# A change to a kernel

A Trainium2 kernel in Tile. Each change is traced through the code before it is run; then its result is given, and at the end why.

## The inputs

From the reference program:

~~~python
kernel_name = 'mk_pixart_resid_d2_seqx_r8_7837e1'
~~~

The reference program's inputs, by name, type and shape:

~~~text
x: float32 [16, 128, 128]
cond_1024: float32 [16, 128]
ctx_1024: float32 [16, 77, 128]
L0_xcond_attn1_wq: float32 [128, 1024]
L0_xcond_attn1_wk: float32 [128, 1024]
L0_xcond_attn1_wv: float32 [128, 1024]
L0_xcond_attn1_wo: float32 [1024, 128]
L0_xcond_attn1_bo: float32 [128]
L0_xcond_attn2_wq: float32 [128, 1024]
L0_xcond_attn2_wk: float32 [128, 1024]
L0_xcond_attn2_wv: float32 [128, 1024]
L0_xcond_attn2_wo: float32 [1024, 128]
L0_xcond_attn2_bo: float32 [128]
L0_xcond_ff_w1: float32 [128, 1024]
L0_xcond_ff_b1: float32 [1024]
L0_xcond_ff_w2: float32 [512, 128]
L0_xcond_ff_b2: float32 [128]
L0_xcond_norm1_w: float32 [128, 256]
L0_xcond_norm1_b: float32 [256]
L0_xcond_norm2_w: float32 [128, 256]
L0_xcond_norm2_b: float32 [256]
L0_xcond_norm3_w: float32 [128, 256]
L0_xcond_norm3_b: float32 [256]
L0_ffn_sg: float32 [352, 128]
L0_ffn_su: float32 [352, 128]
L0_ffn_sd: float32 [128, 352]
L0_ffn_rg: float32 [7, 352, 128]
L0_ffn_ru: float32 [7, 352, 128]
L0_ffn_rd: float32 [7, 128, 352]
L0_ffn_wr: float32 [7, 128]
L0_ffn_rb: float32 [7]
L1_xcond_q_mu: float32 [1, 1, 128]
L1_xcond_q_logsig: float32 [1, 1, 128]
L1_xcond_lnkv_g: float32 [128]
L1_xcond_lnkv_b: float32 [128]
L1_xcond_lnq_g: float32 [128]
L1_xcond_lnq_b: float32 [128]
L1_xcond_lnm_g: float32 [128]
L1_xcond_lnm_b: float32 [128]
L1_xcond_lnp_g: float32 [128]
L1_xcond_lnp_b: float32 [128]
L1_xcond_wk: float32 [128, 128]
L1_xcond_bk: float32 [128]
L1_xcond_wv: float32 [128, 128]
L1_xcond_bv: float32 [128]
L1_xcond_wq: float32 [128, 128]
L1_xcond_bq: float32 [128]
L1_xcond_wu: float32 [128, 128]
L1_xcond_bu: float32 [128]
L1_xcond_w1: float32 [128, 128]
L1_xcond_b1: float32 [128]
L1_xcond_w2: float32 [128, 128]
L1_xcond_b2: float32 [128]
L1_ffn_w_gate: float32 [128, 8]
L1_ffn_b_gate: float32 [8]
L1_ffn_W1: float32 [8, 128, 512]
L1_ffn_b1: float32 [8, 512]
L1_ffn_W2: float32 [8, 512, 128]
L1_ffn_b2: float32 [8, 128]
~~~

## The kernel

This version passes the check below.

~~~python
import math
from contextlib import ExitStack
import concourse.bass as bass
import concourse.tile as tile
from concourse import mybir
from concourse._compat import with_exitstack
from concourse.ap import dram_disjoint_views
from concourse.masks import make_identity
F32 = mybir.dt.float32
I32 = mybir.dt.int32
AF = mybir.ActivationFunctionType
ALU = mybir.AluOpType
AX = mybir.AxisListType
PSUM = bass.MemoryType.PSUM
P = 128
B = 16
D = 128
NC = 77
H = 16
DH = 64
EX0 = 8
I0 = 352
EX1 = 8
M1 = 512
T_SLOTS = 3
LN_EPS = 1e-5
PARTS = ((0, 12), (12, 4))
WBUFS = 5
WT = 1156
IP = 384
def n_tiles(pairs, ne):
    return (pairs + ne * (P - 1)) // P
C_NORM = 0
C_FFB1 = 6
C_LNKV, C_LNQ, C_LNM = 14, 16, 18
C_BK, C_BV, C_BQ, C_B1S = 20, 21, 22, 23
N_COLS = 24
(R_BO1, R_BO2, R_FFB2, R_QMU, R_QLS, R_LNPG, R_LNPB, R_BU, R_B2S) = range(9)
R_COND = 9
R_SMALL = 25
N_ROWS = 25 * 128 + 23
@with_exitstack
def pixart_kernel(
    ctx: ExitStack,
    tc: tile.TileContext,
    x: bass.AP,
    ctx_tok: bass.AP,
    ctx_feat: bass.AP,
    cond_t: bass.AP,
    cols: bass.AP,
    rows: bass.AP,
    norm_w: bass.AP,
    attn_w: bass.AP,
    glu_w: bass.AP,
    moe0_w: bass.AP,
    slot_w: bass.AP,
    moe1_w: bass.AP,
    gate_w: bass.AP,
    out: bass.AP,
):
    nc = tc.nc
    V, S, G, PE = nc.vector, nc.scalar, nc.gpsimd, nc.tensor
    const = ctx.enter_context(tc.tile_pool(name="const", bufs=1))
    sm = ctx.enter_context(tc.tile_pool(name="sm", bufs=6))
    zp = ctx.enter_context(tc.tile_pool(name="zp", bufs=2))
    att_ctx = ExitStack()
    r = const.tile([P, B, D], F32, name="r")
    cols_sb = const.tile([P, N_COLS], F32, name="cols_sb")
    condT = const.tile([P, B], F32, name="condT")
    brow = const.tile([P, 9, D], F32, name="brow")
    srow = const.tile([P, 23], F32, name="srow")
    gluw = const.tile([P, 12, D], F32, name="gluw")
    slotw = const.tile([P, 6, D], F32, name="slotw")
    gatew = const.tile([P, 15], F32, name="gatew")
    wsh = const.tile([P, 3 * IP], F32, name="wsh")
    ccond = const.tile([B, D], F32, name="ccond")
    xr = x.rearrange("b s d -> s b d")
    dma = nc.sync.dma_start
    class Attention:
        def __init__(self, nm, es, groups, ebufs):
            self.nm, self.groups, self.ebufs = nm, groups, ebufs
            self.sb = es.enter_context(tc.tile_pool(name=f"att{nm}", bufs=2, reuse_waits="tile"))
            cross = [gi for ph, gi in groups if ph == 1]
            self.c0, n = cross[0] * GB, len(cross) * GB
            self.ctxT = self.sb.tile([P, n * NC], F32, name=f"ctxT{nm}", bufs=1)
            self.ksize = max(P if ph == 0 else NC for ph, gi in groups)
            self.w = {}
        def load_ctx(self):
            dma(out=self.ctxT, in_=ctx_feat[:, self.c0 * NC :][:, : self.ctxT.shape[1]])
        def load_w(self, k):
            self.w[k] = self.sb.tile([P, 2048], F32, name=f"wa{self.nm}_{k}", bufs=1)
            dma(out=self.w[k], in_=attn_w[k])
    GB = 2
    GT = GB * P
    NA = PARTS[0][1] // GB
    att = Attention("a", att_ctx, [(0, gi) for gi in range(B // GB)] + [(1, gi) for gi in range(NA)], 4)
    x0 = att.sb.tile([P, B, D], F32, name="x0", bufs=1)
    def load_x(b, n):
        dma(out=x0[:, b : b + n, :], in_=xr[:, b : b + n, :])
    normw = att.sb.tile([P, 6, D], F32, name="normw", bufs=1)
    load_x(0, 2)
    dma(out=cols_sb, in_=cols)
    dma(out=condT, in_=cond_t)
    dma(out=normw, in_=norm_w.rearrange("p (k d) -> p k d", d=D))
    att.load_w(0)
    att.load_w(1)
    dma(out=brow, in_=rows[0, 0 : 9 * D].partition_broadcast(P).rearrange("p (k d) -> p k d", d=D))
    dma(out=srow, in_=rows[0, R_SMALL * D : N_ROWS].partition_broadcast(P))
    for b in range(2, B, 2):
        load_x(b, 2)
    att.load_ctx()
    att.load_w(2)
    att.load_w(3)
    dma(out=gluw, in_=glu_w.rearrange("p (k d) -> p k d", d=D))
    dma(out=gatew, in_=gate_w)
    dma(out=wsh, in_=moe0_w[0:P, :])
    dma(out=slotw, in_=slot_w.rearrange("p (k d) -> p k d", d=D))
    dma(out=ccond, in_=rows[0, R_COND * D : (R_COND + B) * D].rearrange("(b d) -> b d", d=D))
    att.psS = att_ctx.enter_context(tc.tile_pool(name="psS", bufs=2, space=PSUM))
    att.psT = att_ctx.enter_context(tc.tile_pool(name="psT", bufs=2, space=PSUM))
    att.psM = att_ctx.enter_context(tc.tile_pool(name="psM", bufs=2, space=PSUM))
    dram = ctx.enter_context(tc.tile_pool(name="dram", bufs=1, space=bass.MemoryType.DRAM))
    zero_sb = zp.tile([P, 4, D], F32, name="zero_sb", tag="z")
    G.memset(zero_sb, 0.0)
    def scratch(nm, nt):
        z = dram.tile([nt * P, D], F32, name=f"sorted_z{nm}")
        y = dram.tile([nt * P, D], F32, name=f"sorted_y{nm}")
        for j in range(0, nt, 4):
            n = min(4, nt - j)
            dma(out=z[j * P : (j + n) * P, :].rearrange("(k p) d -> p k d", p=P), in_=zero_sb[:, :n, :])
        return z, y
    ident = const.tile([P, P], F32, name="ident")
    make_identity(nc, ident)
    def col(i, p=P):
        return cols_sb[:p, i : i + 1]
    ada_sc = const.tile([P, 3, B], F32, name="ada_sc")
    ada_sh = const.tile([P, 3, B], F32, name="ada_sh")
    for k in range(3):
        pe = att.psM.tile([P, 2, B], F32, name=f"ada{k}", tag="mm")
        for j in range(2):
            PE.matmul(pe[:, j, :], lhsT=normw[:, 2 * k + j, :], rhs=condT, start=True, stop=True)
        V.tensor_scalar(ada_sc[:, k, :], pe[:, 0, :], col(C_NORM + 2 * k), 1.0, ALU.add, ALU.add)
        V.tensor_scalar(ada_sh[:, k, :], pe[:, 1, :], col(C_NORM + 2 * k + 1), None, ALU.add)
    mhalf = const.tile([P, 4], F32, name="mhalf")
    G.memset(mhalf, -0.5)
    def small(nm, tag, p, n, lane):
        return sm.tile([P, 4], F32, name=f"{tag}{nm}", tag=f"{tag}{lane}", bufs=2 if type(lane) is int else 6)[:p, :n]
    def rsqrt(v, p, n, nm, lane):
        y = small(nm, "y", p, n, lane)
        G.tensor_tensor(y, v, mhalf[:p, :n], ALU.pow)
        return y
    def ln_stats(src, p, n, nm, lane=""):
        st = sm.tile([P, 4, 6], F32, name=f"st{nm}", tag=f"st{lane}", bufs=2 if type(lane) is int else 6)[:p, :n, :]
        for i in range(n):
            V.bn_stats(st[:, i, :], src[:, i, :])
        me, qe, mo, qo = (st[:, :, k] for k in (1, 2, 4, 5))
        dm, mean, q = (small(nm, k, p, n, lane) for k in ("dm", "mv", "qq"))
        if type(lane) is int:
            G.tensor_tensor(mean, me, mo, ALU.add)
            G.tensor_scalar(mean, mean, -0.5, None, ALU.mult)
        V.tensor_tensor(dm, me, mo, ALU.subtract)
        V.scalar_tensor_tensor(q, qe, D * LN_EPS, qo, ALU.add, ALU.add)
        V.scalar_tensor_tensor(dm, dm, 0.25, dm, ALU.mult, ALU.mult)
        V.scalar_tensor_tensor(q, q, 1.0 / D, dm, ALU.mult, ALU.add)
        rs = rsqrt(q, p, n, nm, lane)
        if type(lane) is int:
            G.tensor_tensor(mean, mean, rs, ALU.mult)
            return rs, mean
        V.tensor_tensor(mean, me, mo, ALU.add)
        V.tensor_scalar(mean, mean, 0.5, None, ALU.mult)
        return rs, mean
    def normalize(dst, src, rs, mean, n):
        for i in range(n):
            V.tensor_scalar(
                dst[:, i, :], src[:, i, :], mean[:, i : i + 1], rs[:, i : i + 1], ALU.subtract, ALU.mult
            )
    def scale_shift(dst, src, rs, nmr, n):
        for i in range(n):
            V.tensor_scalar(dst[:, i, :], src[:, i, :], rs[:, i : i + 1], nmr[:, i : i + 1], ALU.mult, ALU.add)
    def normalize_on(dst, src, rs, nmr, n, k):
        scale_shift(dst, src, rs, nmr, k)
        for i in range(k, n):
            S.activation(dst[:, i, :], src[:, i, :], AF.Identity, bias=nmr[:, i : i + 1], scale=rs[:, i : i + 1])
    def transpose_n(z, p, n, t):
        for i in range(n):
            PE.transpose(t[:, i, :p], z[:, i, :], ident[:p, :p])
        return t
    def row_add(ap, k, n):
        G.tensor_tensor(ap, ap, brow[:, k, :].unsqueeze(1).to_broadcast([P, n, D]), ALU.add)
    def attn_query_key(A, ph, gi):
        b0 = gi * GB
        nm = f"{A.nm}{ph}_{gi}"
        rg = r[:, b0 : b0 + GB, :]
        z = zp.tile([P, 4, D], F32, name=f"za{nm}", tag="z")[:, :GB, :]
        if ph == 0:
            xg = x0[:, b0 : b0 + GB, :]
            rs, mean = ln_stats(xg, P, GB, f"i{nm}", A.lane)
            normalize(rg, xg, rs, mean, GB)
        rs, mean = ln_stats(rg, P, GB, f"j{nm}", A.lane)
        normalize(z, rg, rs, mean, GB)
        row_add(rg, R_BO1 if ph == 0 else R_BO2, GB)
        t = transpose_n(z, P, GB, A.bank("t", [P, 4, P], f"ta{nm}"))
        hT = zp.tile([P, 512], F32, name=f"ha{nm}", tag="h")[:, :GT]
        for i in range(GB):
            b = b0 + i
            S.activation(
                hT[:, i * P : (i + 1) * P], t[:, i, :], AF.Identity,
                bias=ada_sh[:, ph, b : b + 1], scale=ada_sc[:, ph, b : b + 1],
            )
        nk = P if ph == 0 else NC
        kvT = hT if ph == 0 else A.ctxT[:, (b0 - A.c0) * NC : (b0 - A.c0 + GB) * NC]
        wqk, wvo = A.w[2 * ph], A.w[2 * ph + 1]
        qT = A.sb.tile([P, 8, GT], F32, name=f"q{nm}", tag="q")
        kT = A.sb.tile([P, 8, GB * A.ksize], F32, name=f"k{nm}", tag="k")
        for dst, src, w0, n in ((qT, hT, 0, GT), (kT, kvT, 1024, GB * nk)):
            for c in range(0, 8, 2):
                pq = A.bank("mm", [P, 2, 256], f"pq{nm}_{w0}_{c}")
                for j in range(2):
                    w = w0 + (c + j) * P
                    PE.matmul(pq[:, j, :n], lhsT=wqk[:, w : w + P], rhs=src, start=True, stop=True)
                S.copy(dst[:, c : c + 2, :n], pq[:, :, :n])
        return dict(b0=b0, nk=nk, qT=qT, kT=kT, kvT=kvT, w=wvo, nm=nm)
    def attn_value(A, st, i):
        nk, nm = st["nk"], f"{st['nm']}_{i}"
        st["v", i] = v = A.sb.tile([P, H, DH], F32, name=f"v{nm}", tag="v", bufs=4)
        for hh in range(2):
            pv = A.bank("mm", [P, 8, DH], f"pv{nm}_{hh}")
            PE.matmul(
                pv[:nk].rearrange("p h d -> p (h d)"), lhsT=st["kvT"][:, i * nk : (i + 1) * nk],
                rhs=st["w"][:, hh * 512 : (hh + 1) * 512], start=True, stop=True,
            )
            S.copy(v[:nk, hh * 8 : (hh + 1) * 8, :], pv[:nk])
    def scores(A, st, i, hg):
        nk, nm = st["nk"], f"{st['nm']}_{i}_{hg}"
        pairs = A.scores(nm)
        for j in range(4):
            for par in range(2):
                h0, c = par * DH, 4 * hg + j
                PE.matmul(
                    pairs[par // (2 // len(pairs))][:, par % (2 // len(pairs)), j * nk : (j + 1) * nk],
                    lhsT=st["qT"][h0 : h0 + DH, c, i * P : (i + 1) * P],
                    rhs=st["kT"][h0 : h0 + DH, c, i * nk : (i + 1) * nk],
                    start=True, stop=True,
                )
        n = 2 // len(pairs)
        out = []
        for k, ps in enumerate(pairs):
            pv = ps[:, :, : 4 * nk].rearrange("p a (j k) -> p a j k", k=nk)
            mx = sm.tile([P, 2, 4], F32, name=f"mx{nm}_{k}", tag=f"mx{A.lane}")[:, :n]
            V.tensor_reduce(mx, pv, AX.X, ALU.max)
            e = A.sb.tile([P, n, 4, A.ksize], F32, name=f"e{nm}_{k}", tag="e", bufs=A.ebufs)[:, :, :, :nk]
            V.tensor_tensor(e, pv, mx.unsqueeze(3).to_broadcast([P, n, 4, nk]), ALU.subtract)
            S.activation(e, e, AF.Exp, scale=1.0 / math.sqrt(DH))
            ri = sm.tile([P, 2, 4], F32, name=f"ri{nm}_{k}", tag=f"ri{A.lane}")[:, :n]
            V.tensor_reduce(ri, e, AX.X, ALU.add)
            V.reciprocal(ri, ri)
            G.tensor_tensor(e, e, ri.unsqueeze(3).to_broadcast([P, n, 4, nk]), ALU.mult)
            out += [e[:, a] for a in range(n)]
        return out
    def attend_t(A, st, i, hg, e):
        nk, nm = st["nk"], f"{st['nm']}_{i}_{hg}"
        out = []
        for par in range(2):
            t = A.bank("t", [P, 4, P], f"te{nm}_{par}")
            for j in range(4):
                PE.transpose(t[:nk, j, :], e[par][:, j, :], ident)
            eT = A.sb.tile([P, 4, P], F32, name=f"eT{nm}_{par}", tag="eT", bufs=4)
            (S.copy if par == 0 else V.tensor_copy)(eT[:nk], t[:nk])
            out.append(eT)
        return out
    def attend_v(A, st, i, hg, eT, oT):
        nk = st["nk"]
        po = A.bank("mm", [P, 4, P], f"po{st['nm']}_{i}_{hg}")
        for j in range(4):
            for par in range(2):
                PE.matmul(
                    po[par * DH : (par + 1) * DH, j, :], lhsT=st["v", i][:nk, 8 * hg + 2 * j + par, :],
                    rhs=eT[par][:nk, j, :], start=True, stop=True,
                )
        (S.copy if hg == 0 else V.tensor_copy)(oT[:, 4 * hg : 4 * hg + 4, :], po)
    def attn_project(A, st, i, oT):
        b = st["b0"] + i
        y = A.bank("mm", [P, D], f"ya{st['nm']}_{i}")
        for c in range(8):
            PE.matmul(
                y, lhsT=oT[:, c, :], rhs=st["w"][:, 1024 + c * D : 1024 + (c + 1) * D],
                start=(c == 0), stop=(c == 7),
            )
        V.tensor_tensor(r[:, b, :], y, r[:, b, :], ALU.add)
    def attentions(A):
        groups = A.groups
        units = [(n, i) for n in range(len(groups)) for i in range(GB)]
        states = {}
        def prepare(n):
            if n < len(groups):
                states[n] = attn_query_key(A, *groups[n])
                for i in range(GB):
                    attn_value(A, states[n], i)
        prepare(0)
        e_next = [scores(A, states[0], 0, hg) for hg in range(2)]
        late = None
        for n, (g, i) in enumerate(units):
            st, e = states[g], e_next
            if i == 0:
                prepare(g + 1)
            if n + 1 < len(units):
                g1, i1 = units[n + 1]
                e_next = [scores(A, states[g1], i1, hg) for hg in range(2)]
            oT = A.sb.tile([P, 8, P], F32, name=f"oT{A.nm}{g}_{i}", tag="oT")
            eT = [attend_t(A, st, i, hg, e[hg]) for hg in range(2)]
            if late:
                attn_project(A, *late)
            for hg in range(2):
                attend_v(A, st, i, hg, eT[hg], oT)
            late = (st, i, oT)
            if n + 1 == len(units):
                attn_project(A, *late)
            yield
    def glu_prologue(g):
        rg = r[:, 4 * g : 4 * g + 4, :]
        rs, mean = ln_stats(rg, P, 4, f"gl{g}", "")
        z = zp.tile([P, 4, D], F32, name=f"zgl{g}", tag="z")
        normalize(z, rg, rs, mean, 4)
        xg = zp.tile([P, 4, D], F32, name=f"xg{g}", tag="x")
        dma(out=xg, in_=xr[:, 4 * g : 4 * g + 4, :])
        t = transpose_n(z, P, 4, lane(g, [P, 4, P], f"tgl{g}"))
        hT = zp.tile([P, 512], F32, name=f"hg{g}", tag="h")
        for i in range(4):
            b = 4 * g + i
            V.tensor_scalar(
                hT[:, i * P : (i + 1) * P], t[:, i, :], ada_sc[:, 2, b : b + 1], ada_sh[:, 2, b : b + 1],
                ALU.mult, ALU.add,
            )
        row_add(rg, R_FFB2, 4)
        G.tensor_tensor(rg, rg, xg, ALU.add)
        return hT
    def token_major(y, lhs, rhs, n):
        for t in range(4):
            for c in range(n):
                PE.matmul(
                    y[:, t, :], lhsT=lhs(c)[:, t * P : (t + 1) * P], rhs=rhs(c),
                    start=(c == 0), stop=(c == n - 1),
                )
    att.lane = ""
    att.bank = lambda tag, shape, nm: (att.psT if tag == "t" else att.psM).tile(shape, F32, name=nm, tag=tag)
    att.scores = lambda nm: [att.psS.tile([P, 2, 512], F32, name=f"s{nm}", tag="s")]
    for _ in attentions(att):
        pass
    att_ctx.close()
    pools = {}
    stage = ExitStack()
    def psum(es, nm, bufs):
        pools[nm] = es.enter_context(tc.tile_pool(name=f"ps{nm}{len(pools)}", bufs=bufs, space=PSUM, reuse_waits="tile"))
    psum(ctx, "x", 1)
    psum(stage, "wide", 2)
    psum(stage, "lane", 2)
    psum(stage, "b", 3)
    def lane(g, shape, nm):
        if "b" in pools:
            return pools["lane" if g < 3 else "b"].tile(shape, F32, name=nm, tag="t")
        return pools["lane"].tile(shape, F32, name=nm, tag=f"mm{g}")
    def wide(nm):
        return pools["wide"].tile([P, 512], F32, name=nm, tag="s")
    def result(shape, nm):
        return pools["x"].tile(shape, F32, name=nm, tag="x")
    ph = ctx.enter_context(tc.tile_pool(name="ph", bufs=2, reuse_waits="tile"))
    wt = ctx.enter_context(tc.tile_pool(name="wt", bufs=WBUFS, reuse_waits="tile"))
    rt = ctx.enter_context(tc.tile_pool(name="rt", bufs=1, reuse_waits="tile"))
    def glu_body(g, hT, bank, result):
        u = [ph.tile([P, 512], F32, name=f"u{g}_{c}", tag="act", bufs=5) for c in range(4)]
        for c in range(4):
            ps = {}
            for j in (1, 0):
                ps[j] = bank([P, 512], f"glu{g}_{c}_{j}")
                PE.matmul(ps[j], lhsT=gluw[:, 4 * j + c, :], rhs=hT, start=True, stop=True)
            ge = ph.tile([P, 512], F32, name=f"ge{g}_{c}", tag="gate")
            S.activation(ge, ps[1], AF.Gelu, bias=col(C_FFB1 + 4 + c))
            V.scalar_tensor_tensor(u[c], ps[0], col(C_FFB1 + c), ge, ALU.add, ALU.mult)
        y = result([P, 4, D], f"yg{g}")
        token_major(y, lambda c: u[c], lambda c: gluw[:, 8 + c, :], 4)
        rg = r[:, 4 * g : 4 * g + 4, :]
        V.tensor_tensor(rg, y, rg, ALU.add)
    def one_hot_max(lg, ne, nm, oh, lane):
        m = small(nm, "m", P, 4, lane)
        V.tensor_reduce(m, lg, AX.X, ALU.max)
        V.tensor_tensor(oh, lg, m.unsqueeze(2).to_broadcast([P, 4, ne]), ALU.is_equal)
        desc = srow[:, 23 - ne : 23].unsqueeze(1).to_broadcast([P, 4, ne])
        V.tensor_tensor(oh, oh, desc, ALU.mult)
        f = small(nm, "f", P, 4, lane)
        V.tensor_reduce(f, oh, AX.X, ALU.max)
        V.tensor_tensor(oh, oh, f.unsqueeze(2).to_broadcast([P, 4, ne]), ALU.is_equal)
        return m
    def router(i, zT, w0, ne, bias0, nm):
        pl = lane(i, [P, 4, 8], f"pl{nm}")
        for t in range(4):
            PE.matmul(pl[:, t, :ne], lhsT=zT[:, t * P : (t + 1) * P], rhs=gatew[:, w0 : w0 + ne], start=True, stop=True)
        lg = sm.tile([P, 4, 8], F32, name=f"lg{nm}", tag=f"lg{i}", bufs=1)[:, :, :ne]
        V.tensor_tensor(lg, pl[:, :, :ne], srow[:, bias0 : bias0 + ne].unsqueeze(1).to_broadcast([P, 4, ne]), ALU.add)
        return lg
    slots = rt.tile([P, B, D], F32, name="slots")
    before = rt.tile([P, P], F32, name="before")
    G.memset(before, 1.0)
    G.affine_select(
        out=before, in_=before, compare_op=ALU.is_gt, fill=0.0, base=0, pattern=[[1, P]], channel_multiplier=-1
    )
    ones = rt.tile([P, P], F32, name="ones")
    G.memset(ones, 1.0)
    NTM = n_tiles(2 * PARTS[0][1] * P, EX0 - 1)
    tile0 = rt.tile([P, NTM], F32, name="tile0")
    G.iota(tile0, pattern=[[P, NTM]], base=0, channel_multiplier=0, allow_small_or_imprecise_dtypes=True)
    w_issue = []
    class Routed:
        def __init__(self, kind, part, ne, nk, w, w0):
            self.nm = nm = f"{kind}{part}_"
            self.ws, self.then = [], None
            self.part, self.ne, self.nk, self.w, self.w0 = part, ne, nk, w, w0
            self.b0, self.nb = PARTS[part]
            nb = self.nb
            self.nt = n_tiles(nk * nb * P, ne)
            self.sz, self.sy = scratch(nm, self.nt)
            self.z = slots[:, self.b0 : self.b0 + nb, :]
            self.oh = self.tile([P, nk, nb, ne], "oh")
            self.any = self.tile([P, nb + 1, ne], "any")
            self.cum = self.tile([P, nb + 1, ne], "cum")
            self.wk = self.tile([P, nk, nb], "wk")
            V.memset(self.any[:, nb, :], 0.0)
            V.memset(self.cum[:, 0, :], 0.0)
        def tile(self, shape, tag, dt=F32):
            return rt.tile(shape, dt, name=f"{tag}{self.nm}", tag=f"{tag}{self.part}")
        def group(self, i):
            return slice(4 * i, 4 * i + 4)
        def normed(self, i, nm):
            g = self.b0 // 4 + i
            rg = r[:, 4 * g : 4 * g + 4, :]
            rs, mean = ln_stats(rg, P, 4, nm, g)
            z = self.z[:, self.group(i), :]
            scale_shift(z, rg, rs, mean, 4)
            t = transpose_n(z, P, 4, lane(g, [P, 4, P], f"t{nm}"))
            zT = rt.tile([P, 512], F32, name=f"zT{nm}", tag="zT", bufs=3)
            S.copy(zT, t.rearrange("p a b -> p (a b)"))
            return zT
        def count(self, i):
            for b in range(4 * i, 4 * i + 4):
                V.tensor_tensor(self.cum[:, b + 1, :], self.cum[:, b, :], self.any[:, b, :], ALU.add)
        def sort(self):
            nm, ne, nk, nt, nb = self.nm, self.ne, self.nk, self.nt, self.nb
            pr = lane(self.b0 // 4, [P, nb + 1, ne], f"rank{nm}")
            PE.matmul(pr, lhsT=before, rhs=self.any, start=True, stop=False)
            PE.matmul(pr, lhsT=ones, rhs=self.cum, start=False, stop=True)
            ci = rt.tile([P, ne], I32, name=f"ci{nm}", tag="ci")
            V.tensor_scalar(ci, pr[:, nb, :], float(P - 1), None, ALU.add)
            V.tensor_scalar(ci, ci, 7, 7, ALU.logical_shift_right, ALU.logical_shift_left)
            sc = [rt.tile([P, 16], F32, name=f"sc{nm}{k}", tag=f"sc{k}") for k in range(4)]
            for t in sc:
                V.memset(t[:, :8], 0.0)
            V.tensor_copy(sc[0][:, 8 : 8 + ne], ci)
            for k in range(3):
                V.tensor_tensor(
                    sc[k + 1][:, 8 : 8 + ne], sc[k][:, 8 : 8 + ne], sc[k][:, 8 - (1 << k) : 8 + ne - (1 << k)], ALU.add
                )
            ends, starts = sc[3][:, 8 : 8 + ne], sc[3][:, 7 : 7 + ne]
            past = rt.tile([P, NTM, 8], F32, name=f"past{nm}", tag="past")[:1, :nt, :ne]
            V.tensor_tensor(
                past, tile0[:1, :nt].unsqueeze(2).to_broadcast([1, nt, ne]),
                ends[:1].unsqueeze(1).to_broadcast([1, nt, ne]), ALU.is_ge,
            )
            te = rt.tile([1, NTM], F32, name=f"te{nm}", tag="te")[:, :nt]
            V.tensor_reduce(te, past, AX.X, ALU.add)
            self.row = self.tile([1, nt], "row", I32)
            V.tensor_scalar(te, te, float(ne - 1), float(P), ALU.min, ALU.mult)
            V.tensor_scalar(self.row, te, float(self.w0), None, ALU.add)
            at = rt.tile([P, nb, ne], F32, name=f"at{nm}", tag="at")
            V.tensor_tensor(at, pr[:, :nb, :], starts.unsqueeze(1).to_broadcast([P, nb, ne]), ALU.add)
            V.tensor_tensor(self.oh, self.oh, at.unsqueeze(1).to_broadcast([P, nk, nb, ne]), ALU.mult)
            sl = rt.tile([P, nk, nb], F32, name=f"sl{nm}", tag="sl")
            V.tensor_reduce(sl, self.oh, AX.X, ALU.add)
            self.slot = self.tile([P, nk * nb], "slot", I32)
            V.tensor_copy(self.slot, sl.rearrange("p k b -> p (k b)"))
        def weights(self):
            j = len(self.ws)
            if j == self.nt:
                if self.then:
                    self.then.weights()
                return
            w = wt.tile([P, WT], F32, name=f"w{self.nm}{j}", tag="w")
            with tc.issue_after(w_issue[-1]) if w_issue else ExitStack():
                row = nc.sync.value_load(
                    self.row[0:1, j : j + 1], min_val=self.w0, max_val=self.w0 + (self.ne - 1) * P
                )
                w_issue.append(dma(out=w[:, : self.w.shape[1]], in_=self.w[bass.ds(row, P), :]).ins)
            self.ws.append(w)
        def scatter(self):
            nb = self.nb
            views = dram_disjoint_views(self.sz, self.nk * nb)
            for n in range(self.nk * nb):
                G.indirect_dma_start(
                    out=views[n], out_offset=bass.IndirectOffsetOnAxis(ap=self.slot[:, n : n + 1], axis=0),
                    in_=self.z[:, n % nb, :], in_offset=None,
                )
        def tiles(self, up, down):
            nt, zs, zT, acts = self.nt, {}, {}, {}
            while len(self.ws) < min(WBUFS - 1, nt):
                self.weights()
            def turn(j, t):
                if j % 4 == 0:
                    n = min(4, nt - j)
                    zs[0] = rt.tile([P, 4, D], F32, name=f"zs{self.nm}{j}", tag="zs", bufs=2)
                    dma(
                        out=zs[0][:, :n, :],
                        in_=self.sz[j * P : (j + n) * P, :].rearrange("(k p) d -> p k d", p=P),
                    )
                PE.transpose(t, zs[0][:, j % 4, :], ident)
                zT[j] = ph.tile([P, P], F32, name=f"zTn{self.nm}{j}", tag="zTn", bufs=3)
                S.copy(zT[j], t)
            def finish(j):
                y = pools["x"].tile([P, D], F32, name=f"yn{self.nm}{j}", tag="x")
                ys = ph.tile([P, D], F32, name=f"ys{self.nm}{j}", tag="ysn", bufs=4)
                down(self.ws[j], acts[j], y, ys)
                self.weights()
                nc.scalar.dma_start(out=self.sy[j * P : (j + 1) * P, :], in_=ys)
            turn(0, pools["x"].tile([P, P], F32, name=f"tn{self.nm}", tag="x"))
            for j in range(nt + 1):
                steps = up(self.ws[j], zT[j], f"{self.nm}{j}") if j < nt else None
                if steps:
                    spare = next(steps)
                if j + 1 < nt:
                    turn(j + 1, spare)
                if steps:
                    acts[j] = next(steps)
                if j >= 1:
                    finish(j - 1)
        def combine(self, i):
            for b in range(4 * i, 4 * i + 4):
                for k in range(self.nk):
                    yb = ph.tile([P, D], F32, name=f"yg{self.nm}{b}_{k}", tag="ygn", bufs=4)
                    n = k * self.nb + b
                    G.indirect_dma_start(
                        out=yb, out_offset=None, in_=self.sy,
                        in_offset=bass.IndirectOffsetOnAxis(ap=self.slot[:, n : n + 1], axis=0),
                    )
                    rb = r[:, self.b0 + b, :]
                    V.scalar_tensor_tensor(rb, yb, self.wk[:, k, b : b + 1], rb, ALU.mult, ALU.add)
    def moe0_route(R, i):
        nm, gs, g = f"{R.nm}{i}", R.group(i), R.b0 // 4 + i
        zT = R.normed(i, nm)
        ne = EX0 - 1
        lg = router(g, zT, 0, ne, 0, nm)
        m1 = one_hot_max(lg, ne, f"a{nm}", R.oh[:, 0, gs, :], g)
        oh1, oh2 = R.oh[:, 0, gs, :], R.oh[:, 1, gs, :]
        lg2 = sm.tile([P, 4, 8], F32, name=f"lg2{nm}", tag=f"lg2{g}", bufs=1)[:, :, :ne]
        V.scalar_tensor_tensor(lg2, oh1, -3e38, lg, ALU.mult, ALU.add)
        m2 = one_hot_max(lg2, ne, f"b{nm}", oh2, g)
        V.tensor_tensor(R.any[:, gs, :], oh1, oh2, ALU.add)
        R.count(i)
        th = small(nm, "th", P, 4, g)
        V.tensor_tensor(th, m1, m2, ALU.subtract)
        S.activation(th, th, AF.Tanh, scale=0.5)
        V.tensor_scalar(R.wk[:, 0, gs], th, 0.5, 0.5, ALU.mult, ALU.add)
        V.tensor_scalar(R.wk[:, 1, gs], th, -0.5, 0.5, ALU.mult, ALU.add)
        return zT
    def silu_gate(a, gate, up, nm, n):
        th = ph.tile([P, 512], F32, name=f"th{nm}", tag="gate")[:, :n]
        S.activation(th, gate, AF.Tanh, scale=0.5)
        gs = ph.tile([P, 512], F32, name=f"gs{nm}", tag="gate2")[:, :n]
        V.scalar_tensor_tensor(gs, th, 1.0, gate, ALU.add, ALU.mult)
        V.scalar_tensor_tensor(a, gs, 0.5, up, ALU.mult, ALU.mult)
    def moe0_shared(R, i, zT):
        g = R.b0 // 4 + i
        a = [ph.tile([P, 512], F32, name=f"ma{g}_{c}", tag="act", bufs=5) for c in range(3)]
        for c in range(3):
            ps = [wide(f"gu{g}_{c}_{j}") for j in range(2)]
            for j in range(2):
                w = j * IP + c * P
                PE.matmul(ps[j], lhsT=wsh[:, w : w + P], rhs=zT, start=True, stop=True)
            silu_gate(a[c], ps[0], ps[1], f"s{g}_{c}", 512)
        y = pools["x"].tile([P, 4, D], F32, name=f"ym{g}", tag="x")
        token_major(y, lambda c: a[c], lambda c: wsh[:, 2 * IP + c * D : 2 * IP + (c + 1) * D], 3)
        rg = r[:, 4 * g : 4 * g + 4, :]
        V.tensor_tensor(rg, y, rg, ALU.add)
    def moe0_up(w, zT, nm):
        ps = []
        for j in range(2):
            ps.append(wide(f"gu{nm}_{j}"))
            for c in range(3):
                k = j * IP + c * P
                PE.matmul(ps[j][:, c * P : (c + 1) * P], lhsT=w[:, k : k + P], rhs=zT, start=True, stop=True)
            if j == 0:
                yield ps[0][:, IP:]
        a = ph.tile([P, IP], F32, name=f"a{nm}", tag="acts", bufs=4)
        silu_gate(a, ps[0][:, :IP], ps[1][:, :IP], nm, IP)
        yield a
    def moe0_down(w, a, y, ys):
        for c in range(3):
            PE.matmul(
                y, lhsT=a[:, c * P : (c + 1) * P], rhs=w[:, 2 * IP + c * D : 2 * IP + (c + 1) * D],
                start=(c == 0), stop=(c == 2),
            )
        S.copy(ys, y)
    W_K, W_V, W_Q, W_U, W_1, W_2 = range(6)
    SC = math.sqrt(D)
    def work(g, nm, shape=(P, 512)):
        return slp.tile(list(shape), F32, name=nm, tag=f"w{g}", bufs=2)
    def slot_context(g):
        b0, n = 4 * g, 4 * NC
        cg = slp.tile([NC, 4, D], F32, name=f"ctx{g}", tag="ctx")
        with tc.issue_after(w_issue[-1]):
            dma(out=cg, in_=ctx_tok.rearrange("b n d -> n b d")[:, b0 : b0 + 4, :])
        rs, mean = ln_stats(cg, NC, 4, f"c{g}", g)
        z = work(g, f"zc{g}", [P, 4, D])[:NC]
        scale_shift(z, cg, rs, mean, 4)
        t = transpose_n(z, NC, 4, lane(g, [P, 4, P], f"tc{g}"))
        xT = work(g, f"hc{g}")[:, :n]
        V.tensor_scalar(
            xT.rearrange("p (b n) -> p b n", n=NC), t[:, :, :NC], col(C_LNKV), col(C_LNKV + 1), ALU.mult, ALU.add
        )
        pk = lane(g, [P, 512], f"pk{g}")
        PE.matmul(pk[:, :n], lhsT=slotw[:, W_K, :], rhs=xT, start=True, stop=True)
        V.tensor_scalar(skT[:, b0 * NC : b0 * NC + n], pk[:, :n], col(C_BK), -SC, ALU.add, ALU.mult)
        pv = lane(g, [P, 512], f"pvs{g}")
        PE.matmul(pv[:, :n], lhsT=slotw[:, W_V, :], rhs=xT, start=True, stop=True)
        vT = work(g, f"vT{g}")[:, :n]
        V.tensor_scalar(vT, pv[:, :n], col(C_BV), None, ALU.add)
        pu = lane(g, [P, 4, D], f"pu{g}")
        for i in range(4):
            PE.matmul(pu[:NC, i, :], lhsT=vT[:, i * NC : (i + 1) * NC], rhs=slotw[:, W_U, :], start=True, stop=True)
        V.tensor_tensor(
            vu[:, b0 : b0 + 4, 0:D], pu[:NC], brow[:NC, R_BU, :].unsqueeze(1).to_broadcast([NC, 4, D]), ALU.add
        )
    def slot_prologue():
        G.memset(vu[:, :, D : D + 1], 1.0)
        G.tensor_tensor(ccond, ccond, brow[:B, R_B2S, :], ALU.add)
        S.activation(eqs, brow[:, R_QLS, :], AF.Exp)
        for g in range(4):
            slot_context(g)
    def slot_init(g):
        sl, rg = slots[:, 4 * g : 4 * g + 4, :], r[:, 4 * g : 4 * g + 4, :]
        rs, mean = ln_stats(rg, P, 4, f"n{g}", g)
        scale_shift(sl, rg, rs, mean, 4)
        V.tensor_tensor(sl, sl, eqs.unsqueeze(1).to_broadcast([P, 4, D]), ALU.mult)
        row_add(sl, R_QMU, 4)
    def slot_norm_t(g, nm, c):
        sl = slots[:, 4 * g : 4 * g + 4, :]
        rs, mean = ln_stats(sl, P, 4, nm, g)
        z = work(g, f"z{nm}", [P, 4, D])
        normalize_on(z, sl, rs, mean, 4, 2)
        t = transpose_n(z, P, 4, lane(g, [P, 4, P], f"t{nm}"))
        hT = work(g, f"h{nm}")
        S.activation(hT, t.rearrange("p a b -> p (a b)"), AF.Identity, bias=col(c + 1), scale=col(c))
        return hT
    def slot_query(it, g):
        nm = f"q{it}_{g}"
        hT = slot_norm_t(g, nm, C_LNQ)
        pq = lane(g, [P, 512], f"p{nm}")
        PE.matmul(pq, lhsT=slotw[:, W_Q, :], rhs=hT, start=True, stop=True)
        qT = work(g, f"qs{nm}")
        S.activation(qT, pq, AF.Identity, bias=col(C_BQ))
        return qT
    def slot_attend(it, g, qT):
        nm, b0 = f"{it}_{g}", 4 * g
        pl = lane(g, [P, 4, P], f"pls{nm}")[:NC]
        for i in range(4):
            b = b0 + i
            PE.matmul(
                pl[:, i, :], lhsT=skT[:, b * NC : (b + 1) * NC], rhs=qT[:, i * P : (i + 1) * P], start=True, stop=True
            )
        mx = small(nm, "smx", NC, 4, g)
        V.tensor_reduce(mx, pl, AX.X, ALU.min)
        e = work(g, f"se{nm}", [P, 4, P])[:NC]
        ri = small(nm, "sri", NC, 4, g)
        for i in range(4):
            S.activation(e[:, i, :], pl[:, i, :], AF.Exp, bias=mx[:, i : i + 1], scale=-1.0, accum_out=ri[:, i : i + 1])
        V.reciprocal(ri, ri)
        for i in range(4):
            G.tensor_scalar(e[:, i, :], e[:, i, :], ri[:, i : i + 1], 1e-8, ALU.mult, ALU.add)
        return e
    def slot_update(it, g, e):
        nm, b0 = f"{it}_{g}", 4 * g
        for h in range(2):
            pu = lane(g, [P, 2, D + 1], f"su{nm}_{h}")
            for i in range(2):
                k = 2 * h + i
                PE.matmul(pu[:, i, :], lhsT=e[:, k, :], rhs=vu[:, b0 + k, :], start=True, stop=True)
            ri = small(f"{nm}_{h}", "sru", P, 2, g)
            V.reciprocal(ri, pu[:, :, D])
            for i in range(2):
                sl = slots[:, b0 + 2 * h + i, :]
                V.scalar_tensor_tensor(sl, pu[:, i, 0:D], ri[:, i : i + 1], sl, ALU.mult, ALU.add)
    def slot_mlp_in(it, g):
        return slot_norm_t(g, f"m{it}_{g}", C_LNM)
    def slot_mlp(it, g, hT):
        nm = f"{it}_{g}"
        sl = slots[:, 4 * g : 4 * g + 4, :]
        p1 = lane(g, [P, 512], f"p1{nm}")
        PE.matmul(p1, lhsT=slotw[:, W_1, :], rhs=hT, start=True, stop=True)
        ge = work(g, f"sge{nm}")
        S.activation(ge, p1, AF.Gelu, bias=col(C_B1S))
        y = lane(g, [P, 4, D], f"ys{nm}")
        PE.matmul(y.rearrange("p a d -> p (a d)"), lhsT=ident, rhs=sl.rearrange("p a d -> p (a d)"), start=True, stop=False)
        for t in range(4):
            b = 4 * g + t
            PE.matmul(y[:, t, :], lhsT=ident[:B, b : b + 1].to_broadcast([B, P]), rhs=ccond, start=False, stop=False)
            PE.matmul(
                y[:, t, :], lhsT=ge[:, t * P : (t + 1) * P], rhs=slotw[:, W_2, :], start=False, stop=(t == 3)
            )
        return y
    def slot_close(it, g, y):
        sl = slots[:, 4 * g : 4 * g + 4, :]
        rs, mean = ln_stats(y, P, 4, f"p{it}_{g}", g)
        normalize_on(sl, y, rs, mean, 4, 0)
        for k, op in ((R_LNPG, ALU.mult), (R_LNPB, ALU.add)):
            V.tensor_tensor(sl, sl, brow[:, k, :].unsqueeze(1).to_broadcast([P, 4, D]), op)
    def moe1_route(R, i):
        nm, gs, g = f"{R.nm}{i}", R.group(i), R.b0 // 4 + i
        zT = R.normed(i, nm)
        lg = router(g, zT, 7, EX1, 7, nm)
        m = one_hot_max(lg, EX1, nm, R.oh[:, 0, gs, :], g)
        V.tensor_copy(R.any[:, gs, :], R.oh[:, 0, gs, :])
        R.count(i)
        ex = sm.tile([P, 4, 8], F32, name=f"ex{nm}", tag=f"lg2{g}", bufs=1)
        V.tensor_tensor(ex, lg, m.unsqueeze(2).to_broadcast([P, 4, EX1]), ALU.subtract)
        S.activation(ex, ex, AF.Exp)
        pm = R.wk[:, 0, gs]
        V.tensor_reduce(pm, ex, AX.X, ALU.add)
        V.reciprocal(pm, pm)
    def moe1_up(w, zT, nm):
        acts = []
        for j in range(2):
            ps = wide(f"h1{nm}_{j}")
            spare = ps[:, 3 * P :]
            for c in range(2):
                k = (2 * j + c) * P
                PE.matmul(ps[:, c * P : (c + 1) * P], lhsT=w[:, k : k + P], rhs=zT, start=True, stop=True)
            a = ph.tile([P, 2, P], F32, name=f"a{nm}_{j}", tag="acts", bufs=4)
            for c in range(2):
                src, b1 = ps[:, c * P : (c + 1) * P], 2 * M1 + 2 * j + c
                if j == 0:
                    S.activation(a[:, c, :], src, AF.Relu, bias=w[:, b1 : b1 + 1])
                else:
                    V.tensor_scalar(a[:, c, :], src, w[:, b1 : b1 + 1], 0.0, ALU.add, ALU.max)
                acts.append(a[:, c, :])
            if j == 0:
                yield spare
        yield acts
    def moe1_down(w, a, y, ys):
        for c in range(4):
            PE.matmul(y, lhsT=a[c], rhs=w[:, M1 + c * D : M1 + (c + 1) * D], start=(c == 0), stop=(c == 3))
        V.tensor_tensor(ys, y, w[:, 2 * M1 + 4 : 2 * M1 + 4 + D], ALU.add)
    outr = out.rearrange("b s d -> s b d")
    def slot_turn(it, gs):
        qs = {g: slot_query(it, g) for g in gs}
        es = {g: slot_attend(it, g, qs[g]) for g in gs}
        hs = {}
        for g in gs:
            slot_update(it, g, es[g])
            hs[g] = slot_mlp_in(it, g)
        ys = {g: slot_mlp(it, g, hs[g]) for g in gs}
        for g in gs:
            slot_close(it, g, ys[g])
            if it == T_SLOTS - 1:
                rg = r[:, 4 * g : 4 * g + 4, :]
                V.tensor_tensor(rg, rg, slots[:, 4 * g : 4 * g + 4, :], ALU.add)
    def route(R, rt_):
        return [rt_(R, i) for i in range(R.nb // 4)]
    def sort(R):
        R.sort()
        R.scatter()
    m0 = [Routed("m", p, EX0 - 1, 2, moe0_w, P) for p in range(2)]
    glu_h = [glu_prologue(0)]
    for g in range(3):
        if g < 2:
            glu_h.append(glu_prologue(g + 1))
        glu_body(g, glu_h[g], lambda shape, nm: wide(nm), result)
    zA = route(m0[0], moe0_route)
    sort(m0[0])
    for _ in range(WBUFS - 1):
        m0[0].weights()
    for i in range(3):
        moe0_shared(m0[0], i, zA[i])
    with ExitStack() as es:
        att = Attention("b", es, [(1, gi) for gi in range(NA, B // GB)], 8)
        att.lane = "b"
        att.bank = lambda tag, shape, nm: lane(3, shape, nm)
        att.scores = lambda nm: [lane(3, [P, 1, 512], f"s{nm}_{par}") for par in range(2)]
        att.load_ctx()
        for k in (2, 3):
            att.load_w(k)
        for _ in attentions(att):
            pass
    glu_body(3, glu_prologue(3), *[lambda shape, nm: lane(3, shape, nm)] * 2)
    zB = route(m0[1], moe0_route)
    sort(m0[1])
    m0[0].then = m0[1]
    stage.close()
    del pools["b"]
    psum(ctx, "wide", 3)
    psum(ctx, "lane", 1)
    slp = ctx.enter_context(tc.tile_pool(name="slp", bufs=1, reuse_waits="tile"))
    skT = slp.tile([P, B * NC], F32, name="skT")
    vu = slp.tile([NC, B, D + 1], F32, name="vu")
    eqs = slp.tile([P, D], F32, name="eqs")
    m0[0].tiles(moe0_up, moe0_down)
    moe0_shared(m0[1], 0, zB[0])
    m0[1].tiles(moe0_up, moe0_down)
    slot_prologue()
    for i in range(3):
        m0[0].combine(i)
        slot_init(i)
    m0[1].combine(0)
    slot_init(3)
    for it in range(T_SLOTS):
        slot_turn(it, range(4))
    m1 = [Routed("n", p, EX1, 1, moe1_w, 0) for p in range(2)]
    for p in range(2):
        route(m1[p], moe1_route)
        sort(m1[p])
        m1[p].tiles(moe1_up, moe1_down)
    for p in range(2):
        for i in range(PARTS[p][1] // 4):
            m1[p].combine(i)
            b0 = PARTS[p][0] + 4 * i
            dma(out=outr[:, b0 : b0 + 4, :], in_=r[:, b0 : b0 + 4, :])
def _layout(a):
    import numpy as np
    cat = np.concatenate
    def chunks(w):
        return cat(np.split(w, w.shape[0] // P, axis=0), axis=1)
    def column(*vs):
        return cat([v.reshape(-1, P).T for v in vs], axis=1)
    l0, l1 = "L0_xcond_", "L1_xcond_"
    cols = column(
        *[a[f"{l0}norm{k}_b"] for k in (1, 2, 3)], a[l0 + "ff_b1"],
        *[a[l1 + n] for n in ("lnkv_g", "lnkv_b", "lnq_g", "lnq_b", "lnm_g", "lnm_b", "bk", "bv", "bq", "b1")],
    )
    rows = cat(
        [a[l0 + n].ravel() for n in ("attn1_bo", "attn2_bo", "ff_b2")]
        + [a[l1 + n].ravel() for n in ("q_mu", "q_logsig", "lnp_g", "lnp_b", "bu", "b2")]
        + [a["cond_1024"].ravel(), a["L0_ffn_rb"], a["L1_ffn_b_gate"], np.arange(8, 0, -1, dtype=np.float32)]
    )[None]
    attn = []
    for k in ("attn1_", "attn2_"):
        attn.append(cat([a[l0 + k + "wq"], a[l0 + k + "wk"]], axis=1))
        attn.append(cat([a[l0 + k + "wv"], chunks(a[l0 + k + "wo"])], axis=1))
    f = "L0_ffn_"
    gs = [a[f + "sg"], *a[f + "rg"]]
    us = [a[f + "su"], *a[f + "ru"]]
    ds = [a[f + "sd"], *a[f + "rd"]]
    def wide(w):
        return cat([w, np.zeros((w.shape[0], IP - I0), np.float32)], axis=1)
    moe0 = [cat([wide(g.T), wide(u.T), chunks(wide(d).T)], axis=1) for g, u, d in zip(gs, us, ds)]
    moe1 = [
        cat([w1, chunks(w2), b1.reshape(-1, P).T, np.broadcast_to(b2, (P, D))], axis=1)
        for w1, w2, b1, b2 in zip(*[a["L1_ffn_" + n] for n in ("W1", "W2", "b1", "b2")])
    ]
    return {
        "x": a["x"],
        "ctx_tok": a["ctx_1024"],
        "ctx_feat": a["ctx_1024"].reshape(B * NC, D).T,
        "cond_t": a["cond_1024"].T,
        "cols": cols,
        "rows": rows,
        "norm_w": cat([a[f"{l0}norm{k}_w"] for k in (1, 2, 3)], axis=1),
        "attn_w": np.stack(attn),
        "glu_w": cat([a[l0 + "ff_w1"], chunks(a[l0 + "ff_w2"])], axis=1),
        "moe0_w": cat(moe0, axis=0),
        "slot_w": cat([a[l1 + n] for n in ("wk", "wv", "wq", "wu", "w1", "w2")], axis=1),
        "moe1_w": cat(moe1, axis=0),
        "gate_w": cat([a[f + "wr"].T, a["L1_ffn_w_gate"]], axis=1),
    }
def kernel(**inputs):
    import numpy as _np
    import concourse.bacc as _bacc
    import concourse.tile as _tile
    from concourse import mybir as _mybir
    from concourse.bass_utils import run_bass_kernel_spmd as _run
    nc = _bacc.Bacc("TRN2", target_bir_lowering=False, num_devices=1)
    arrays, args = {}, []
    for name, v in _layout({k: _np.asarray(v) for k, v in inputs.items()}).items():
        v = _np.ascontiguousarray(v)
        arrays[f"in_{name}_dram"] = v
        args.append(nc.dram_tensor(f"in_{name}_dram", v.shape, _mybir.dt.from_np(v.dtype), kind="ExternalInput").ap())
    args.append(nc.dram_tensor("out_0_dram", (B, P, D), _mybir.dt.float32, kind="ExternalOutput").ap())
    with _tile.TileContext(nc) as tc:
        pixart_kernel(tc, *args)
    r = _run(nc, [arrays], core_ids=[0])
    return r.results[0]["out_0_dram"]
~~~

## The check

Each version is built for the chip and then run in the instruction-level simulator with its race detector on. The run must end, and the outputs must be finite and agree with the reference within bounds. A version can fail by a data race, a semaphore race, a deadlock, NaN or inf, wrong values, a read of memory that it has not written, or a refusal by the build. The simulator fills memory that was never written with NaN and refuses most reads of bytes that still belong to an earlier tile. Tile gives a tile its slot at its first write; tiles of one tag take their slots in the order in which the code first writes them, while other ready work may be reordered; a deadlock over slots is found when the kernel is built.

## Change 1, to the kernel above

~~~diff
--- before.py
+++ after.py
@@ -222,7 +222,7 @@
         return dict(b0=b0, nk=nk, qT=qT, kT=kT, kvT=kvT, w=wvo, nm=nm)
     def attn_value(A, st, i):
         nk, nm = st["nk"], f"{st['nm']}_{i}"
-        st["v", i] = v = A.sb.tile([P, H, DH], F32, name=f"v{nm}", tag="v", bufs=4)
+        st["v", i] = v = A.sb.tile([P, H, DH], F32, name=f"v{nm}", tag="v", bufs=A.vbufs)
         for hh in range(2):
             pv = A.bank("mm", [P, 8, DH], f"pv{nm}_{hh}")
             PE.matmul(
@@ -295,7 +295,8 @@
             if n < len(groups):
                 states[n] = attn_query_key(A, *groups[n])
                 for i in range(GB):
-                    attn_value(A, states[n], i)
+                    if n == 0 or A.vbufs > GB:
+                        attn_value(A, states[n], i)
         prepare(0)
         e_next = [scores(A, states[0], 0, hg) for hg in range(2)]
         late = None
@@ -312,6 +313,8 @@
                 attn_project(A, *late)
             for hg in range(2):
                 attend_v(A, st, i, hg, eT[hg], oT)
+            if A.vbufs == GB and g + 1 < len(groups):
+                attn_value(A, states[g + 1], i)
             late = (st, i, oT)
             if n + 1 == len(units):
                 attn_project(A, *late)
@@ -341,7 +344,7 @@
                     y[:, t, :], lhsT=lhs(c)[:, t * P : (t + 1) * P], rhs=rhs(c),
                     start=(c == 0), stop=(c == n - 1),
                 )
-    att.lane = ""
+    att.lane, att.vbufs = "", 4
     att.bank = lambda tag, shape, nm: (att.psT if tag == "t" else att.psM).tile(shape, F32, name=nm, tag=tag)
     att.scores = lambda nm: [att.psS.tile([P, 2, 512], F32, name=f"s{nm}", tag="s")]
     for _ in attentions(att):
@@ -367,7 +370,7 @@
     wt = ctx.enter_context(tc.tile_pool(name="wt", bufs=WBUFS, reuse_waits="tile"))
     rt = ctx.enter_context(tc.tile_pool(name="rt", bufs=1, reuse_waits="tile"))
     def glu_body(g, hT, bank, result):
-        u = [ph.tile([P, 512], F32, name=f"u{g}_{c}", tag="act", bufs=5) for c in range(4)]
+        u = [ph.tile([P, 512], F32, name=f"u{g}_{c}", tag="act", bufs=4) for c in range(4)]
         for c in range(4):
             ps = {}
             for j in (1, 0):
@@ -559,14 +562,14 @@
         V.tensor_scalar(R.wk[:, 1, gs], th, -0.5, 0.5, ALU.mult, ALU.add)
         return zT
     def silu_gate(a, gate, up, nm, n):
-        th = ph.tile([P, 512], F32, name=f"th{nm}", tag="gate")[:, :n]
+        th = ph.tile([P, n], F32, name=f"th{nm}", tag=f"th{n}")
         S.activation(th, gate, AF.Tanh, scale=0.5)
-        gs = ph.tile([P, 512], F32, name=f"gs{nm}", tag="gate2")[:, :n]
+        gs = ph.tile([P, n], F32, name=f"gs{nm}", tag=f"gs{n}")
         V.scalar_tensor_tensor(gs, th, 1.0, gate, ALU.add, ALU.mult)
         V.scalar_tensor_tensor(a, gs, 0.5, up, ALU.mult, ALU.mult)
     def moe0_shared(R, i, zT):
         g = R.b0 // 4 + i
-        a = [ph.tile([P, 512], F32, name=f"ma{g}_{c}", tag="act", bufs=5) for c in range(3)]
+        a = [ph.tile([P, 512], F32, name=f"ma{g}_{c}", tag="act", bufs=4) for c in range(3)]
         for c in range(3):
             ps = [wide(f"gu{g}_{c}_{j}") for j in range(2)]
             for j in range(2):
@@ -778,7 +781,7 @@
         moe0_shared(m0[0], i, zA[i])
     with ExitStack() as es:
         att = Attention("b", es, [(1, gi) for gi in range(NA, B // GB)], 8)
-        att.lane = "b"
+        att.lane, att.vbufs = "b", 2
         att.bank = lambda tag, shape, nm: lane(3, shape, nm)
         att.scores = lambda nm: [lane(3, [P, 1, 512], f"s{nm}_{par}") for par in range(2)]
         att.load_ctx()
~~~

### Trace

1. The hunks, in order.
- `attn_value`: tag "v" of pool `att{nm}` takes `bufs=A.vbufs`.
- `prepare`: values are made there only for `n == 0` or when `A.vbufs > GB`.
- The unit loop: after `attend_v`, when `A.vbufs == GB`, `attn_value(A, states[g + 1], i)` is issued.
- First attention: `vbufs` is 4.
- `glu_body` and `moe0_shared`: tag "act" of pool `ph` goes from 5 slots to 4.
- `silu_gate`: tags "gate" and "gate2" become `th{n}` and `gs{n}`, with exact widths of 512 or 384.
- Second attention: `vbufs` is 2.

2. Is `vbufs` set before its first read? The constructor makes no "v" tile. `att.lane, att.vbufs = "", 4` precedes the first `attentions(att)`, and the "b" object gets 2 before its own call. With 4 > 2 the first attention runs `attn_value` in `prepare` and skips the added call, so its stream is unchanged.

3. Second attention by hand: `NA` = 6 and B/GB = 8, so the groups are gi 6 and 7, and the units are (0,0), (0,1), (1,0), (1,1).
- `prepare(0)` writes v(0,0) and v(0,1), filling both slots.
- Unit (0,0): `prepare(1)` makes q and k only; the scores of (0,1) are made; `attend_v` reads v(0,0); the added call writes v(1,0).
- Unit (0,1): scores of (1,0) need only q and k; `attend_v` reads v(0,1); then v(1,1) is written.
- Unit (1,0): g + 1 = 2 is not below 2, so nothing is added; `attend_v` reads v(1,0).
- Unit (1,1): it reads v(1,1).
Every value is written under key `("v", i)` of its own state before its read, and `states[1]` exists from unit (0,0) on.

4. Could v(1,0) wait for a reader that comes later? It takes the slot of v(0,0), whose only readers are the sixteen matmuls of `attend_v` in unit (0,0), all earlier in the code. `attn_project` reads `oT` and `st["w"]`, not v. v(1,1) follows the reads of v(0,1) likewise. Tile's tracking gives the copy a wait on those matmuls. No wait points forward.

5. Is the input of the moved value matmul still alive? `kvT` for ph = 1 is a slice of `A.ctxT`, which has `bufs=1` and one writer, and the weight is `A.w[3]`, also single. Neither slot turns over. Only `v[:nk]` is written and only `[:nk]` is read, with nk = 77, so the smaller ring exposes no unwritten rows.

6. PSUM for the moved call: `lane(3, ...)` gives pool "b", tag "t", 3 slots. The order in unit (0,0) is now te tiles, po for hg 0 and 1, then pv for hh 0 and 1, then the next unit's scores. Each po leaves through a copy into `oT` and each pv through `S.copy` into v. The pv copy needs the v slot, which is released by matmuls that already hold their po banks. Score tiles leave through the subtract into `e`, with 8 buffers, two units of four, so those for the next unit do not wait on v. No cycle appears. Reader and writer of one bank are ordered by tile dependencies.

7. Tag "act" with 4 slots: `glu_body` holds u[0..3] at once, exactly 4. `token_major` runs t outside and c inside, so u(0)[0] is last read at t = 3. Then u(1)[0] waits for it. At that point glu 1 may hold both "wide" banks; does the earlier `token_major` need one? Its output is `pools["x"]`, one slot, taken in code order, and its operands are already written. So it finishes, and u(1)[0] proceeds.

8. `moe0_shared` on the same ring: a(0) takes three slots, a(1)[0] the fourth, a(1)[1] the slot of a(0)[0]. That needs the `token_major` of call 0, which uses "x" and a(0) only. Glu 3 then takes four after call 2; its banks are in pool "b", which no `moe0_shared` uses. The last `moe0_shared(m0[1], 0, ...)` comes after glu 3. All waits go backwards.

9. `silu_gate`: n is 512 or IP = 384. th is written by `S.activation` over the full [P, n] and read by the next VectorE line, and gs likewise. Operands are `gate` and `up` in PSUM in separate instructions, so each has one PSUM tensor input, which is what the Trainium skill's PSUM page requires of VectorE. Tag "gate" stays for `ge`. Splitting only removes slot waits; each ring has 2 slots and each tile dies within the call. `th{g}` in pool `sm` is a different pool.

10. Space: `ph` before, in bytes per partition: act 10240, gate 4096, gate2 4096, zTn 1536, ysn 2048, acts 6144, ygn 2048, total 30208. After: act 8192, gate 4096, th512 4096, gs512 4096, th384 3072, gs384 3072, and the same 11776, total 38400. Growth is 8192. In attention "b" the v ring falls from 4 × 4096 to 2 × 4096, also 8192.

11. Sum while "b" is open, padded to 32 bytes: const 28384, sm 7808, zp 12288, ph 38400, wt 5 × 4640 = 23200, rt 23936, "b" 1248 + 16384 + 16384 + 9856 + 8192 + 9984 + 8192 + 8192 = 78432. The total is 212448, against 208 KiB = 212992, the usable size the Trainium skill's SBUF page states approximately. The old total is also 212448, since the two changes cancel exactly. So this peak needs no more than the version that passed.

12. Other stages: the `slp` stage replaces 78432 by 4928 + 8256 + 512 + 2048 + 16384 = 32128, total 166144, so the 8192 fits. The first attention closes before `ph` opens, and its ring is unchanged. The shifted addresses in `ph` and "b" overlie dead tiles, whose releases Tile waits for tile by tile.

13. Weighing: no forward wait, no unwritten read and no space growth at the peak was found. The riskiest new access is the write of v(1,i) into a two-slot ring, closed by `attend_v(A, st, i, hg, eT[hg], oT)` standing directly before the added call. The second is the tight space, closed by the equal 8192-byte exchange. The forecast is that the version passes.

Verdict before the run: it passes the check (chance of passing: 92 in 100).

### Result

The version passed the check.

## Why change 1 passed

A near version deadlocked:

~~~text
DeadlockException: Deadlock detected!
Tile anyn1__9142 (needed by I-9145, InstMemset from kernel.py::426) is waiting for a slot of tag 'any1' of pool 'rt' (bufs=1); all of that tag's slots are held by anym1__3996.
Tile cumn1__9143 (needed by I-9146, InstMemset from kernel.py::427) is waiting for a slot of tag 'cum1' of pool 'rt' (bufs=1); all of that tag's slots are held by cumm1__3997.
Tile scn0_0_9309 (needed by I-9313, InstMemset from kernel.py::455) is waiting for a slot of tag 'sc0' of pool 'rt' (bufs=1); all of that tag's slots are held by scm1_0_5485.
[cut]
~~~

From that version to this one:

~~~diff
--- before.py
+++ after.py
@@ -296,5 +296,6 @@
                 states[n] = attn_query_key(A, *groups[n])
                 for i in range(GB):
-                    attn_value(A, states[n], i)
+                    if n == 0 or A.vbufs > GB:
+                        attn_value(A, states[n], i)
         prepare(0)
         e_next = [scores(A, states[0], 0, hg) for hg in range(2)]
@@ -313,4 +314,6 @@
             for hg in range(2):
                 attend_v(A, st, i, hg, eT[hg], oT)
+            if A.vbufs == GB and g + 1 < len(groups):
+                attn_value(A, states[g + 1], i)
             late = (st, i, oT)
             if n + 1 == len(units):
~~~

The place most likely to break is the two-slot "v" ring of attention "b". Its `prepare(0)` fills both slots with the values of group 0, and `prepare(g + 1)` runs at `i == 0`, before any `attend_v` of that unit.

The near version lacks the guard `if n == 0 or A.vbufs > GB:` and the call after `attend_v`. There `prepare(1)` asks for v(1,0) while v(0,0) and v(0,1) are still to be read by `attend_v` calls that come later in the code. The new tile's pv bank in pool "b" then waits for a copy into v that has no slot. Likely, those waiting pv tiles and the later te and po tiles of the same three-slot ring block each other; the cut message does not print that pair. The printed lines, `anyn1_` waiting for `anym1_` and `scn0_0` for `scm1_0`, are downstream: routing of part 1 follows attention "b" and never ends.

In this version `attn_value(A, states[g + 1], i)` stands after the `attend_v` loop of unit (g, i), so v(1,i) waits only for reads already issued. The rule comes from the code and Tile's slot order: a tile must not need a slot whose last reader waits behind it.

On a chip. No chip run of this version is shown, and a pass in the simulator leaves that open.

The trace in hindsight. The forecast was right. Steps 3 and 4 decided it: each v of group 1 is written directly after the last read of the v it replaces. Step 6 rightly checks the PSUM ring that the moved call shares.

Step 11's "const 28384" recounts correctly: the tiles of the pool `const`, padded to 32 bytes, add to 28384 (among them r 8192, gluw 6144, brow 4608, wsh 4608, slotw 3072). The sum's conclusion rests on the exchange of 8192 bytes, which holds, since the old and new peaks are equal; the pass settles the space doubt.

Step 3's "filling both slots" matches the code, and its four units recount correctly.

To carry over. When a ring is cut to the number of tiles live in one group, check that each prefetching write stands after the last read of the tile it replaces, and that PSUM tiles queued behind it do not serve that read.
